# Rework of PSUM bank assignment and engine order in the last head's tail, with some reordering in the first layer

A Trainium2 kernel in raw Bass, reviewed for correctness before it was run.

## The reference

~~~python
import numpy as np
import jax
import jax.numpy as jnp
def _softmax(x, axis=-1):
    return jax.nn.softmax(x, axis=axis)
def _gelu(x):
    return jax.nn.gelu(x, approximate=True)
def _silu(x):
    return jax.nn.silu(x)
def _sigmoid(x):
    return jax.nn.sigmoid(x)
def _layernorm(x, axis=-1, eps=1e-05):
    m = jnp.mean(x, axis=axis, keepdims=True)
    v = jnp.var(x, axis=axis, keepdims=True)
    return (x - m) / jnp.sqrt(v + eps)
def _scatter_add(tgt, idx, src, axis=0):
    return tgt.at[idx].add(src)
def _segment_sum(src, seg, n):
    return jax.ops.segment_sum(src, seg, n)
kernel_name = 'mk_xattn_seq_d2_seqx_r4_3d58a9'
def setup_inputs(seed: int=0):
    np.random.seed(seed)
    _w = jnp.asarray
    def _rec_inputs():
        import jax
        import jax.numpy as jnp
        _rk = jax.random.key(seed)
        x = -0.0003929 + 0.9999 * jax.random.normal(jax.random.fold_in(_rk, 1), (2, 512, 256), jnp.float32)
        _lenS = 512 - jax.random.randint(jax.random.fold_in(_rk, 7), (2,), 0, max(1, 512 // 4) + 1, jnp.int32)
        _lenS2 = 1024 - jax.random.randint(jax.random.fold_in(_rk, 8), (2,), 0, max(1, 1024 // 4) + 1, jnp.int32)
        _ctx_768P = jax.random.normal(jax.random.fold_in(_rk, 11), (2, 16, 192), jnp.float32)
        _ctx_768c = jax.random.dirichlet(jax.random.fold_in(_rk, 511), 0.3 * jnp.ones((16,), jnp.float32), (2, 1024))
        _ctx_768t = jnp.einsum('bsk,bkd->bsd', _ctx_768c, _ctx_768P)
        _ctx_768t = _ctx_768t * jax.lax.rsqrt(jnp.mean(jnp.square(_ctx_768t)) + 1e-12) * 0.953939
        ctx_768 = -7.36909e-05 + 0.999899 * (_ctx_768t + 0.3 * jax.random.normal(jax.random.fold_in(_rk, 611), (2, 1024, 192), jnp.float32))
        _validS = jnp.arange(512)[None, :] < _lenS[:, None]
        _validS2 = jnp.arange(1024)[None, :] < _lenS2[:, None]
        _causal = jnp.tril(jnp.ones((512, 512), dtype=bool))
        mask_BxS2_if1 = jnp.where(jnp.ones((2, 1024), dtype=bool), 1, 0).astype(jnp.int32)
        return (x, ctx_768, mask_BxS2_if1)
    x, ctx_768, mask_BxS2_if1 = _rec_inputs()
    def _L0_xattn_setup():
        import jax, jax.numpy as jnp
        import numpy as np
        EPS = 1e-05
        def _layer_norm(x, gamma, beta):
            mu = jnp.mean(x, axis=-1, keepdims=True)
            var = jnp.mean(jnp.square(x - mu), axis=-1, keepdims=True)
            return (x - mu) * jax.lax.rsqrt(var + EPS) * gamma + beta
        key = jax.random.key(seed)
        ks = jax.random.split(key, 12)
        B, Nq, Nkv = (8, 512, 512)
        E, Q, KV = (256, 256, 192)
        def lin(k, fan_in, shape):
            bound = 1.0 / np.sqrt(fan_in)
            return jax.random.uniform(k, shape, jnp.float32, -bound, bound)
        return {'q_feat': jax.random.normal(ks[0], (B, Nq, Q), jnp.float32), 'kv_feat': jax.random.normal(ks[1], (B, Nkv, KV), jnp.float32), 'Wq': lin(ks[2], Q, (E, Q)), 'bq': lin(ks[3], Q, (E,)), 'Wk': lin(ks[4], KV, (E, KV)), 'bk': lin(ks[5], KV, (E,)), 'Wv': lin(ks[6], KV, (E, KV)), 'bv': lin(ks[7], KV, (E,)), 'Wd': lin(ks[8], E, (E, E)), 'bd': lin(ks[9], E, (E,)), 'g_q': jnp.ones((Q,), jnp.float32), 'be_q': jnp.zeros((Q,), jnp.float32), 'g_kv': jnp.ones((KV,), jnp.float32), 'be_kv': jnp.zeros((KV,), jnp.float32)}
    _L0_xattn_all = _L0_xattn_setup()
    _L0_xattn_in = {k: v for k, v in _L0_xattn_all.items() if k in ('Wq', 'bq', 'Wk', 'bk', 'Wv', 'bv', 'Wd', 'bd', 'g_q', 'be_q', 'g_kv', 'be_kv')}
    del _L0_xattn_all
    def _L1_xattn_setup():
        import jax, jax.numpy as jnp
        import numpy as np
        import math
        H = 8
        D = 256
        D_I = 256
        D_L = 192
        EPS = 1e-05
        key = jax.random.key(seed)
        ks = jax.random.split(key, 8)
        B, NQ, NK = (8, 196, 128)
        img_embed = jax.random.normal(ks[0], (B, NQ, D_I), dtype=jnp.float32)
        sent_embed = jax.random.normal(ks[1], (B, NK, D_L), dtype=jnp.float32)
        atten_mask = jnp.ones((B, NK), dtype=jnp.int32)
        Wq = jax.random.normal(ks[2], (D_I, H * D), dtype=jnp.float32) * (1.0 / math.sqrt(D_I))
        Wk = jax.random.normal(ks[3], (D_L, H * D), dtype=jnp.float32) * (1.0 / math.sqrt(D_L))
        Wv = jax.random.normal(ks[4], (D_L, H * D), dtype=jnp.float32) * (1.0 / math.sqrt(D_L))
        Wo = jax.random.normal(ks[5], (H * D, D_I), dtype=jnp.float32) * (1.0 / math.sqrt(H * D))
        gamma = jnp.ones((D_I,), dtype=jnp.float32)
        beta = jnp.zeros((D_I,), dtype=jnp.float32)
        return {'img_embed': img_embed, 'sent_embed': sent_embed, 'atten_mask': atten_mask, 'Wq': Wq, 'Wk': Wk, 'Wv': Wv, 'Wo': Wo, 'gamma': gamma, 'beta': beta}
    _L1_xattn_all = _L1_xattn_setup()
    _L1_xattn_in = {k: v for k, v in _L1_xattn_all.items() if k in ('Wq', 'Wk', 'Wv', 'Wo', 'gamma', 'beta')}
    del _L1_xattn_all
    return {'x': x, 'ctx_768': ctx_768, 'mask_BxS2_if1': mask_BxS2_if1, 'L0_xattn_Wq': _L0_xattn_in['Wq'], 'L0_xattn_bq': _L0_xattn_in['bq'], 'L0_xattn_Wk': _L0_xattn_in['Wk'], 'L0_xattn_bk': _L0_xattn_in['bk'], 'L0_xattn_Wv': _L0_xattn_in['Wv'], 'L0_xattn_bv': _L0_xattn_in['bv'], 'L0_xattn_Wd': _L0_xattn_in['Wd'], 'L0_xattn_bd': _L0_xattn_in['bd'], 'L0_xattn_g_q': _L0_xattn_in['g_q'], 'L0_xattn_be_q': _L0_xattn_in['be_q'], 'L0_xattn_g_kv': _L0_xattn_in['g_kv'], 'L0_xattn_be_kv': _L0_xattn_in['be_kv'], 'L1_xattn_Wq': _L1_xattn_in['Wq'], 'L1_xattn_Wk': _L1_xattn_in['Wk'], 'L1_xattn_Wv': _L1_xattn_in['Wv'], 'L1_xattn_Wo': _L1_xattn_in['Wo'], 'L1_xattn_gamma': _L1_xattn_in['gamma'], 'L1_xattn_beta': _L1_xattn_in['beta']}
def reference(x, ctx_768, mask_BxS2_if1, L0_xattn_Wq, L0_xattn_bq, L0_xattn_Wk, L0_xattn_bk, L0_xattn_Wv, L0_xattn_bv, L0_xattn_Wd, L0_xattn_bd, L0_xattn_g_q, L0_xattn_be_q, L0_xattn_g_kv, L0_xattn_be_kv, L1_xattn_Wq, L1_xattn_Wk, L1_xattn_Wv, L1_xattn_Wo, L1_xattn_gamma, L1_xattn_beta):
    import jax
    import jax.numpy as jnp
    def _L0_xattn_ref(q_feat, kv_feat, Wq, bq, Wk, bk, Wv, bv, Wd, bd, g_q, be_q, g_kv, be_kv):
        import jax, jax.numpy as jnp
        import numpy as np
        EPS = 1e-05
        def _layer_norm(x, gamma, beta):
            mu = jnp.mean(x, axis=-1, keepdims=True)
            var = jnp.mean(jnp.square(x - mu), axis=-1, keepdims=True)
            return (x - mu) * jax.lax.rsqrt(var + EPS) * gamma + beta
        qn = _layer_norm(q_feat, g_q, be_q)
        kvn = _layer_norm(kv_feat, g_kv, be_kv)
        q = jnp.einsum('bnq,eq->bne', qn, Wq) + bq
        k = jnp.einsum('bmk,ek->bme', kvn, Wk) + bk
        v = jnp.einsum('bmk,ek->bme', kvn, Wv) + bv
        scores = jnp.einsum('bne,bme->bnm', q, k)
        attn = jax.nn.softmax(scores, axis=-1)
        ctx = jnp.einsum('bnm,bme->bne', attn, v)
        hidden = jnp.einsum('bne,fe->bnf', ctx, Wd) + bd
        return q_feat + hidden
    def _L1_xattn_ref(img_embed, sent_embed, atten_mask, Wq, Wk, Wv, Wo, gamma, beta):
        import jax, jax.numpy as jnp
        import numpy as np
        import math
        H = 8
        D = 256
        D_I = 256
        D_L = 192
        EPS = 1e-05
        B = img_embed.shape[0]
        Q = (img_embed @ Wq).reshape(B, -1, H, D).transpose(0, 2, 1, 3)
        K = (sent_embed @ Wk).reshape(B, -1, H, D).transpose(0, 2, 1, 3)
        V = (sent_embed @ Wv).reshape(B, -1, H, D).transpose(0, 2, 1, 3)
        score = jnp.einsum('bhqd,bhkd->bhqk', Q, K) / math.sqrt(D)
        mask = (atten_mask != 0)[:, None, None, :]
        score = jnp.where(mask, score, -jnp.inf)
        attn = jax.nn.softmax(score, axis=-1)
        ctx = jnp.einsum('bhqk,bhkd->bqhd', attn, V).reshape(B, -1, H * D)
        out = ctx @ Wo + img_embed
        mu = jnp.mean(out, axis=-1, keepdims=True)
        var = jnp.var(out, axis=-1, keepdims=True)
        return (out - mu) * jax.lax.rsqrt(var + EPS) * gamma + beta
    x = _L0_xattn_ref(x, ctx_768, L0_xattn_Wq, L0_xattn_bq, L0_xattn_Wk, L0_xattn_bk, L0_xattn_Wv, L0_xattn_bv, L0_xattn_Wd, L0_xattn_bd, L0_xattn_g_q, L0_xattn_be_q, L0_xattn_g_kv, L0_xattn_be_kv)
    x = _L1_xattn_ref(x, ctx_768, mask_BxS2_if1, L1_xattn_Wq, L1_xattn_Wk, L1_xattn_Wv, L1_xattn_Wo, L1_xattn_gamma, L1_xattn_beta)
    return x
_drawn_inputs = setup_inputs
def setup_inputs(seed=0):
    import zlib
    import numpy as np
    out = dict(_drawn_inputs(seed))
    spreads = {'L0_xattn_g_q': (1.0, 0.2),
     'L0_xattn_be_q': (0.0, 0.306),
     'L0_xattn_g_kv': (1.0, 0.2),
     'L0_xattn_be_kv': (0.0, 0.275),
     'L1_xattn_gamma': (1.0, 0.2),
     'L1_xattn_beta': (0.0, 0.1)}
    factors = {'L0_xattn_bq': 4.167, 'L0_xattn_bk': 8.0, 'L0_xattn_bv': 2.795}
    for name, (base, spread) in spreads.items():
        noise = np.random.default_rng([zlib.crc32(name.encode()), seed]).standard_normal(out[name].shape)
        drawn = base * np.exp(spread * noise) if base else spread * noise
        out[name] = jnp.asarray(drawn.astype(out[name].dtype))
    for name, factor in factors.items():
        out[name] = (out[name] * factor).astype(out[name].dtype)
    return out
~~~

## The kernel before

This version passed the check below.

Parts that the change does not touch are left out, as marked.

~~~python
import concourse.bass as bass
from concourse import mybir
from concourse.alu_op_type import AluOpType as ALU
from contextlib import ExitStack
P = 128
BATCHES = 2
QUERIES = 512
KEYS = 1024
DIM = 256
CTX = 192
REM = CTX - P
HEADS = 8
QT = QUERIES // P
KT = KEYS // P
DT = DIM // P
BANK = 512
EPS = 1e-5
LN_TILES = KT + QT
CTX_HALF = KT // 2
CTX_ORDER = [*range(CTX_HALF, KT), *range(CTX_HALF)]
FIN_SHARED = QT // 2
BIG = 3.0e38
C_BQ, C_BK, C_BV, N_COLS = 0, 2, 4, 6
(PC_A0, PC_B0, PC_A1, PC_KA0, PC_KR0, PC_V00, PC_V01, PC_KA1, PC_KR1, PC_V10, PC_V11) = range(11)
HI_OF = {PC_A0: 1, PC_B0: 2, PC_A1: 3, PC_KA0: 4, PC_KR0: 5, PC_V00: 7, PC_V01: 9,
# ... lines 26 to 28 left out
CHUNKS = 6
X_CHUNKS = DT
def centred_no(b, t):
    return b * LN_TILES + (t - KT if t >= KT else QT + CTX_ORDER.index(t))
def slot_no(h, j):
    return 8 * h + (8 + j)
def task_no(h, j):
    if isinstance(h, int) and h == HEADS - 1 and j >= 6:
        return TASKS0 + 8 * h + (j - 4)
# ... lines 38 to 44 left out
def build(nc, x, context, mask, weights_a, weights_b, keys_t, vectors, rows, rows_kv, rows_q, identity, out):
    f32, f32r, i32 = mybir.dt.float32, mybir.dt.float32r, mybir.dt.int32
    ACT = mybir.ActivationFunctionType
    AX = mybir.AxisListType
# ... lines 49 to 51 left out
    with ExitStack() as stack:
        def sb(name, shape, dt=f32, on=stack):
            return on.enter_context(nc.sbuf_tensor(name, shape, dt))
        def sem(name):
            return stack.enter_context(nc.semaphore(name))
# ... lines 57 to 101 left out
        probs_t_lo.append(sb("probs_t_lo1", [P, KT, QUERIES], f32r))
        spread = b_full[:, :, :].rearrange("p k (n q) -> p (k n) q", q=P)
        outb = row_vecs[:, 0, :]
        finals = [probs, neg_scores]
        def ps(name, width):
            return stack.enter_context(nc.psum_tensor(name, [P, width], f32))
        ps_scores = ps("ps_scores", 2 * BANK)
        ps_turn = [ps(f"ps_turn{c}", BANK) for c in range(2)]
        ps_o = [ps(f"ps_o{c}", BANK) for c in range(2)]
        ps_out = ps("ps_out", BANK)
        ps_task = ps("ps_task", BANK)
        def out_bank(idx):
            if isinstance(idx, int) and idx < 8:
                return (ps_out, ps_task, ps_o[0], ps_o[1])[idx % 4][:, 0:DIM]
            if isinstance(idx, int) and idx >= 8 * HEADS:
                return (ps_out, ps_task, ps_scores, ps_scores[:, BANK:])[idx % 4][:, 0:DIM]
            return ps_out[:, 0:DIM]
        def task_bank(task):
            return ps_out if isinstance(task, int) and task < TASKS0 + 6 and task % 2 else ps_task
        vec_bank = ps_o[1]
        def chunk_bank(b, c):
            sides = [ps_scores[:, 0:BANK], ps_scores[:, BANK:2 * BANK]]
            if b == 0:
                return [ps_turn[0], ps_turn[1], sides[0], ps_o[0], sides[1], ps_o[1]][c]
            return [ps_o[0], ps_o[1], sides[0], sides[1], ps_turn[0], ps_turn[1]][c]
        ring_loaded = [sem(f"ring_loaded{r}") for r in range(2)]
        ctx_loaded = [sem(f"ctx_loaded{b}") for b in range(BATCHES)]
        x_loaded = [sem(f"x_loaded{b}") for b in range(BATCHES)]
        cols_loaded = sem("cols_loaded")
        ident_loaded = sem("ident_loaded")
        q_rows_loaded = sem("q_rows_loaded")
        kv_rows_loaded = sem("kv_rows_loaded")
        row_vecs_loaded = sem("row_vecs_loaded")
        mask_loaded = sem("mask_loaded")
        mask_made = sem("mask_made")
# ... lines 137 to 192 left out
        def _(sp):
# ... lines 194 to 201 left out
            sp.dma_start(row_vecs[:, :, :], rows.partition_broadcast(P)).then_inc(row_vecs_loaded, 16)
            def piece(k, src, dst=None):
                dst = ring[k % 2][:, :] if dst is None else dst
                sp.wait_ge(piece_split, k - 1)
# ... lines 206 to 327 left out
        def _(pe):
            def three(dst, left, right, start, stop):
# ... lines 330 to 332 left out
                return pe.matmul(dst, ll, rh, start=False, stop=stop)
            def absorb(task, m):
                dst = task_bank(task)[:, 0:DIM]
                for k in range(DT):
                    left, right = slice(k * DIM + m * P, k * DIM + (m + 1) * P), slice((DT + k) * DIM, (DT + k + 1) * DIM)
                    last = three(dst, (w_hi[:, left], w_lo[:, left]), (w_hi[:, right], w_lo[:, right]),
                                 k == 0, k == DT - 1)
                last.then_inc(task_done, 1)
            def queries(task, b, m):
                for k in range(DT):
                    s, mv = slice(m * P, (m + 1) * P), slice(b * QUERIES, (b + 1) * QUERIES)
                    last = three(task_bank(task)[:, :], (a_hi[:, k, s], a_lo[:, k, s]),
                                 (xt_hi[:, k, mv], xt_lo[:, k, mv]), k == 0, k == DT - 1)
                last.then_inc(task_done, 1)
            def scores(h, j):
                b, q = j // QT, slice((j % QT) * P, (j % QT + 1) * P)
                s = slot_no(h, j)
                if not (isinstance(s, int) and s == 0):
                    pe.wait_ge(min_made, s)
                passes = ((q_hi[b][:, 0, q], key_hi[b]), (q_hi[b][:, 0, q], key_lo[b]),
                          (q_lo[b][:, 0, q], key_hi[b]), (q_hi[b][:, 1, q], key_rem[b]),
                          (q_lo[b][:, 1, q], key_rem[b]))
                for i, (left, right) in enumerate(passes):
                    for half in range(2):
                        n = slice(half * BANK, (half + 1) * BANK)
                        last = pe.matmul(ps_scores[:, n], left, right[:, n],
                                         start=(i == 0), stop=(i == len(passes) - 1))
                last.then_inc(scored, 1)
            def turn_probs(h, j):
                s = slot_no(h, j)
                for c in range(2):
                    if c == 0:
                        pe.wait_ge(exped, s + 1)
                    if not (isinstance(s, int) and s == 0):
                        pe.wait_ge(pt_split, 2 * s + (c - 1))
                    for k in range(4):
                        kt = 4 * c + k
                        last = pe.transpose(ps_turn[c][:, k * P:(k + 1) * P],
                                            probs[:, kt * P:(kt + 1) * P], ident[:, :])
                    last.then_inc(probs_turned, 1)
            def values(h, b, c):
                if c == 0:
                    s = slot_no(h, b * QT)
                    pe.wait_ge(pt_split, 2 * s + 2 * QT)
                    if not (isinstance(s, int) and s == 0):
                        pe.wait_ge(o_split, 4 * h + (4 + 2 * b))
                hi, lo = probs_t_hi[b], probs_t_lo[b]
                for kt in (2 * c, 2 * c + 1):
                    first, end = kt == 0, kt == KT - 1
                    pe.matmul(ps_o[0][:, :], val_hi[b][:, kt, :], hi[:, kt, :], start=first, stop=False)
                    pe.matmul(ps_o[0][:, :], val_hi[b][:, kt, :], lo[:, kt, :], start=False, stop=False)
                    pe.matmul(ps_o[0][:, :], val_lo[b][:, kt, :], hi[:, kt, :], start=False, stop=end)
                    pe.matmul(ps_o[1][:, :], val_rem[b][:, kt, :], hi[:, kt, :], start=first, stop=False)
                    last = pe.matmul(ps_o[1][:, :], val_rem[b][:, kt, :], lo[:, kt, :], start=False, stop=end)
                last.then_inc(valued, 1)
            def project(h, j):
                s = slot_no(h, j)
                q = slice((j % QT) * P, (j % QT + 1) * P)
                first, is_last = j % QT == 0, isinstance(s, int) and s >= 8 * HEADS
                if first:
                    pe.wait_ge(o_split, 4 * h + (4 + 2 * (j // QT) + 2) - (1 if is_last and j > 0 else 0))
                    if j == 0:
                        if isinstance(h, int) and h == -1:
                            pe.wait_ge(task_free, T_B0b + 1)
                        else:
                            pe.wait_ge(b_split, h + 1)
                if isinstance(s, int) and s < 8:
                    if s == 0:
                        pe.wait_ge(task_free, T_A1b + 1)
                    elif s >= QT:
                        pe.wait_ge(added, s - (QT - 1))
                elif is_last:
                    if s == 8 * HEADS + 2:
                        pe.wait_ge(min_made, 8 * (HEADS + 1))
                    pe.wait_ge(added, s if j == 0 else s - (QT - 1) if j >= QT else 8 * HEADS)
                else:
                    pe.wait_ge(added, s)
                dst = out_bank(s)
                for k in range(2):
                    if first and is_last and j > 0 and k == 1:
                        pe.wait_ge(o_split, 4 * h + (4 + 2 * (j // QT) + 2))
                    if k == 0:
                        three(dst, (o_hi[:, 0, q], o_lo[:, 0, q]), (b_hi[:, 0, :], b_lo[:, 0, :]), True, False)
                    else:
                        pe.matmul(dst, o_hi[:, 1, q], b_hi[:, 1, :], start=False, stop=False)
                        last = pe.matmul(dst, o_lo[:, 1, q], b_lo[:, 1, :], start=False, stop=True)
                last.then_inc(projected, 1)
            def turn_y(b):
                pe.wait_ge(added, QT * (b + 1))
                for c in range(DT):
                    for t in range(QT):
                        last = pe.transpose(ps_o[c][:, t * P:(t + 1) * P],
                                            resid[:, b * QT + t, c * P:(c + 1) * P], ident[:, :])
                    last.then_inc(y_turned, 1)
            def turn_chunk(b, c):
                i = CHUNKS * b + c
                if c < X_CHUNKS:
# ... lines 430 to 438 left out
                if b == 0 and c == CHUNKS - 1:
                    pe.wait_ge(task_free, T_VEC + 1)
                if b and c == 0:
                    pe.wait_ge(chunk_split, CHUNKS)
                elif b and c == 2:
                    pe.wait_ge(min_made, QT)
                elif b and c == 4:
                    pe.wait_ge(pt_split, 2 * QT)
                dst = chunk_bank(b, c)
                for t in range(4):
                    last = pe.transpose(dst[:, t * P:(t + 1) * P], src[t], ident[:, :])
                last.then_inc(chunk_turned, 1)
            def free(task):
                if task >= 2:
                    pe.wait_ge(task_free, task - 1)
            pe.wait_ge(spread_made, DT)
            pe.wait_ge(ring_loaded[0], 16)
# ... lines 456 to 465 left out
            for n in range(3):
                for k in range(DT):
                    left = spread[:, k, :] if n == 2 else raw[:, (DT + k) * DIM + n * P:(DT + k) * DIM + (n + 1) * P]
                    last = pe.matmul(vec_bank[:, n:n + 1], left, cols[:, C_BQ + k:C_BQ + k + 1],
                                     start=(k == 0), stop=(k == DT - 1))
            last.then_inc(task_done, 1)
            for c in range(X_CHUNKS, CHUNKS):
                turn_chunk(0, c)
            pe.wait_ge(chunk_split, X_CHUNKS)
            pe.wait_ge(task_free, T_VEC + 1)
            queries(T_Q0, 0, 0)
            queries(T_Q0b, 0, 1)
            pe.wait_ge(task_free, T_Q0b + 1)
            pe.wait_ge(chunk_split, CHUNKS)
            scores(-1, 0)
            pe.wait_ge(piece_split, PC_B0 + 1)
# ... lines 482 to 488 left out
            for k in range(DT):
                last = pe.matmul(ps_out[:, 0:DIM], spread[:, DT + k, :], raw[:, (DT + k) * DIM:(DT + k + 1) * DIM],
                                 start=(k == 0), stop=(k == DT - 1))
            last.then_inc(task_done, 1)
            scores(-1, 2)
            turn_probs(-1, 1)
            scores(-1, 3)
            turn_probs(-1, 2)
            turn_chunk(1, 0)
            turn_chunk(1, 1)
            turn_probs(-1, 3)
            pe.wait_ge(chunk_split, CHUNKS + X_CHUNKS)
            for m in range(2):
                free(T_Q1 + m)
                queries(T_Q1 + m, 1, m)
            pe.wait_ge(vals0_split, 2)
            for c in range(QT):
                values(-1, 0, c)
                if c == 1:
                    turn_chunk(1, 2)
                if c == 2:
                    for n in range(3, CHUNKS):
                        turn_chunk(1, n)
            pe.wait_ge(task_free, T_Q1b + 1)
            pe.wait_ge(chunk_split, 2 * CHUNKS)
            scores(-1, 4)
            pe.wait_ge(piece_split, PC_A1 + 1)
            absorb(T_A1, 0)
            absorb(T_A1b, 1)
            scores(-1, 5)
            turn_probs(-1, 4)
            for t in range(QT):
                project(-1, t)
            scores(-1, 6)
            turn_probs(-1, 5)
            turn_y(0)
            scores(-1, 7)
            turn_probs(-1, 6)
            pe.wait_ge(y_split, DT)
            pe.wait_ge(task_free, T_A1b + 1)
            queries(T_QH, 0, 0)
            queries(T_QHb, 0, 1)
            turn_probs(-1, 7)
            def first_body():
                for j in range(2 * QT):
                    if j > 0:
                        turn_probs(0, j - 1)
                    if j == 0:
                        pe.wait_ge(piece_split, PC_KR0 + 1)
                        pe.wait_ge(task_free, T_QHb + 1)
                    if j == 3:
                        turn_y(1)
                    if j == QT:
                        pe.wait_ge(piece_split, pieces_a(0))
                        pe.wait_ge(task_free, task_no(0, 1))
                        absorb(task_no(0, 2), 0)
                        pe.wait_ge(piece_split, PC_V11 + 1)
                        pe.wait_ge(task_free, task_no(0, 2))
                    scores(0, j)
                    if j == 0:
# ... lines 549 to 560 left out
                    if j == 5:
                        pe.wait_ge(task_free, task_no(0, 4))
                        queries(task_no(0, 4), 0, 0)
                    if j >= 6:
                        if j == 6:
                            pe.wait_ge(piece_split, pieces_b(0))
                        pe.wait_ge(task_free, task_no(0, j))
                        absorb(task_no(0, j), j - 6)
                    if j >= QT:
                        values(0, 0, j - QT)
                    if j == 4:
                        absorb(task_no(0, 3), 1)
                    if j == 5:
                        queries(task_no(0, 5), 0, 1)
            def body(h):
                last_head = isinstance(h, int) and h == HEADS - 1
                for j in range(2 * QT):
                    b = j // QT
                    if j > 0:
                        turn_probs(h, j - 1)
                    else:
                        turn_probs(h - 1, 2 * QT - 1)
                    if j % QT == 0:
                        pe.wait_ge(task_free, task_no(h, -2 if j == 0 else 2))
                    scores(h, j)
                    if not (last_head and 2 <= j < 6):
                        pe.wait_ge(task_free, task_no(h, j))
                        if j < 2:
                            queries(None, 1, j)
                        elif j < 4:
                            if j == 2:
                                pe.wait_ge(piece_split, pieces_a(h))
                            absorb(None, j - 2)
                        elif j < 6:
                            queries(None, 0, j - 4)
                        else:
                            if j == 6:
                                pe.wait_ge(piece_split, pieces_b(h))
                            absorb(None, j - 6)
                    if b == 1:
                        values(h, 0, j - QT)
                    else:
                        values(h - 1, 1, j)
                    if not (last_head and j == 2 * QT - 1):
                        project(h - 1, j)
            first_body()
            with pe.Fori(1, HEADS - 1) as h:
                body(h)
            body(HEADS - 1)
            turn_probs(HEADS - 1, 2 * QT - 1)
            project(HEADS - 2, 2 * QT - 1)
            for c in range(QT):
                values(HEADS - 1, 1, c)
                if c == 0:
                    for t in range(QT):
                        project(HEADS - 1, t)
            for c in range(QT):
                project(HEADS - 1, QT + c)
        @block.scalar
        def _(act):
            act.dma_start(cols[:, :], vectors).then_inc(cols_loaded, 16)
            act.dma_start(ident[:, :], identity).then_inc(ident_loaded, 16)
            def exp(h, j):
                s = slot_no(h, j)
                if not (isinstance(s, int) and s == 0):
                    act.wait_ge(probs_turned, 2 * s)
                act.wait_ge(min_made, s + 1)
                act.activation(probs[:, :], neg_scores[:, :], ACT.Exp, bias=row_min[:, j:j + 1],
                               scale=-1.0, accum_out=row_sum[:, j:j + 1]).then_inc(exped, 1)
            def round_probs(h, j):
                s, b = slot_no(h, j), j // QT
                if j % QT == 0 and not (isinstance(s, int) and s < 8):
                    act.wait_ge(valued, s - 4)
                q = slice((j % QT) * P, (j % QT + 1) * P)
                for c in range(2):
                    act.wait_ge(probs_turned, 2 * s + (c + 1))
                    act.activation(probs_t_hi[b][:, 4 * c:4 * c + 4, q],
                                   ps_turn[c][:, :].rearrange("p (k q) -> p k q", k=4), ACT.Copy)\
                        .then_inc(pt_hi_made, 1)
            def round_outputs(h, b):
                s = slot_no(h, b * QT)
                act.wait_ge(valued, s + 4)
                if not (isinstance(s, int) and s == 0):
                    act.wait_ge(projected, s)
                for k in range(2):
                    act.activation(o_hi[:, k, :], ps_o[k][:, :], ACT.Copy).then_inc(o_hi_made, 1)
                act.activation(o_lo[REM:P, 1, :], ps_o[1][0:REM, :], ACT.Copy).then_inc(o_hi_made, 1)
            def round_a(task, m, scale):
                act.wait_ge(task_done, task + 1)
                act.activation(a_hi[:, m, :], task_bank(task)[:, 0:DIM], ACT.Copy, scale=scale).then_inc(task_hi, 1)
            def round_b(task, m):
                act.wait_ge(task_done, task + 1)
                if m == 1:
                    act.activation(b_lo[0:REM, 1, :], task_bank(task)[0:REM, 0:DIM], ACT.Copy).then_inc(b_above, 1)
                act.activation(b_hi[:, m, :], task_bank(task)[:, 0:DIM], ACT.Copy).then_inc(task_hi, 1)
            def round_queries(task, b, m, layer):
                act.wait_ge(task_done, task + 1)
                if layer:
                    act.activation(q_hi[b][:, m, :], task_bank(task)[:, :], ACT.Copy).then_inc(task_hi, 1)
                else:
                    act.activation(q_hi[b][:, m, :], task_bank(task)[:, :], ACT.Identity,
                                   bias=vec[:, m:m + 1]).then_inc(task_hi, 1)
            def keep_b(task, m):
                act.wait_ge(task_done, task + 1)
                act.activation(b_full[:, m, :], ps_task[:, 0:DIM], ACT.Copy).then_inc(task_free, 1)
            def round_weights(loaded, r):
                act.wait_ge(ring_loaded[r], loaded)
                act.activation(w_hi[:, :], ring[r][:, :], ACT.Copy).then_inc(piece_hi, 1)
            def round_keys(k, b):
                act.wait_ge(scored, 4 * (b + 1))
                act.wait_ge(ring_loaded[k % 2], 16 * (k // 2 + 1))
                act.activation(key_hi[b][:, :], ring[k % 2][:, :], ACT.Copy).then_inc(piece_hi, 1)
                k += 1
                act.wait_ge(ring_loaded[k % 2], 16 * (k // 2 + 1))
                act.activation(key_rem[b][:, :], ring[k % 2][:, :], ACT.Copy).then_inc(piece_hi, 1)
            def round_values(k, b):
                act.wait_ge(valued, 4 * (b + 1))
                for g in range(2):
                    src = ring[(k + g) % 2][:, 0:CTX * KT // 2].rearrange("p (t l) -> p t l", l=CTX)
                    t = slice(g * KT // 2, (g + 1) * KT // 2)
                    act.wait_ge(ring_loaded[(k + g) % 2], 16 * ((k + g) // 2 + 1))
                    act.activation(val_hi[b][:, t, :], src[:, :, 0:P], ACT.Copy).then_inc(piece_hi, 1)
                    act.activation(val_rem[b][:, t, 0:REM], src[:, :, P:CTX], ACT.Copy).then_inc(piece_hi, 1)
            def scale_tiles(b, tiles, rstds):
                act.wait_ge(rstd_made, rstds)
                for t in tiles:
                    n = b * LN_TILES + t
                    dst = kvn[b][:, t, 0:CTX] if t < KT else xn[:, b * QT + t - KT, :]
                    act.wait_ge(centred, centred_no(b, t) + 1)
                    act.activation(dst, dst, ACT.Copy, scale=rstd[:, n:n + 1]).then_inc(scaled, 1)
            def double_context(b, half):
                t = slice(half * CTX_HALF, (half + 1) * CTX_HALF)
                act.wait_ge(ctx_normed[half], CTX_HALF * (b + 1))
                act.activation(kvn[b][:, t, CTX:2 * P], kvn[b][:, t, P:CTX], ACT.Copy).then_inc(doubled, 1)
            def round_chunk(b, c):
                if c < X_CHUNKS:
                    dst = xt_hi[:, c, b * QUERIES:(b + 1) * QUERIES]
                else:
                    half, f = (c - X_CHUNKS) // 2, (c - X_CHUNKS) % 2
                    dst = (key_rem if f else key_hi)[b][:, half * BANK:(half + 1) * BANK]
                act.wait_ge(chunk_turned, CHUNKS * b + c + 1)
                act.activation(dst, chunk_bank(b, c)[:, 0:BANK], ACT.Copy).then_inc(chunk_rounded, 1)
            def round_vals0(b):
                act.activation(val_hi[b][:, :, :], kvn[b][:, :, 0:P], ACT.Copy).then_inc(vals0_hi, 1)
                act.activation(val_rem[b][:, :, 0:REM], kvn[b][:, :, P:CTX], ACT.Copy).then_inc(vals0_hi, 1)
            def round_y(b):
                for c in range(DT):
# ... lines 708 to 798 left out
            def body(h):
                last_head = isinstance(h, int) and h == HEADS - 1
                for j in range(2 * QT):
                    if j > 0:
                        round_probs(h, j - 1)
                    else:
                        round_probs(h - 1, 2 * QT - 1)
                    exp(h, j)
                    if not (last_head and 2 <= j < 6):
                        task = task_no(h, j)
                        if j < 2:
                            round_queries(task, 1, j, 1)
                        elif j < 4:
                            round_a(task, j - 2, -1.0 / 16)
                        elif j < 6:
                            round_queries(task, 0, j - 4, 1)
                        else:
                            if j == 6:
                                act.wait_ge(b_split, h)
                            keep_b(task, j - 6)
                    if j == 1 and not last_head:
                        act.wait_ge(task_done, task_no(h, 0))
                        round_weights(16 * h + 16 * (PC_V11 // 2 + 1), 1)
                    if j == 3:
                        act.wait_ge(task_done, task_no(h, 4) if not last_head else TASKS0 + 8 * h + 2)
                        round_weights(16 * h + 16 * (PC_V11 // 2 + 2), 0)
                        round_outputs(h - 1, 1)
                    if j == 2 * QT - 1:
                        if last_head:
                            round_probs(h, j)
                        round_outputs(h, 0)
            first_body()
            with act.Fori(1, HEADS - 1) as h:
                body(h)
            body(HEADS - 1)
            def scale_finals(b):
                act.wait_ge(fin_rstd, b + 1)
                for t in range(FIN_SHARED):
                    n = b * QT + t
                    act.wait_ge(fin_centred, n + 1)
                    act.activation(finals[b][:, t * DIM:(t + 1) * DIM], resid[:, n, :], ACT.Copy,
                                   scale=rstd[:, n:n + 1]).then_inc(fin_scaled, 1)
            scale_finals(0)
            round_outputs(HEADS - 1, 1)
            scale_finals(1)
        @block.vector
        def _(dve):
            def invert(j):
                dve.reciprocal(row_inv[:, j:j + 1], row_sum[:, j:j + 1]).then_inc(inv_made, 1)
            def minimum(h, j, layer):
                s, b = slot_no(h, j), j // QT
                if not (isinstance(s, int) and s == 0):
# ... lines 851 to 856 left out
                if layer:
                    dve.wait_ge(mask_made, 2)
                    dve.tensor_tensor_reduce(
                        out=neg_scores[:, :], in0=ps_scores[:, :], in1=mask_bias[:, b, :], scale=1.0, scalar=BIG,
                        op0=ALU.add, op1=ALU.min, accum_out=row_min[:, j:j + 1]).then_inc(min_made, 1)
                else:
                    dve.wait_ge(shift_made, b + 1)
                    dve.tensor_scalar(neg_scores[:, :], ps_scores[:, :], neg_shift[:, j:j + 1], None,
                                      ALU.add, ALU.min, accum_out=row_min[:, j:j + 1]).then_inc(min_made, 1)
            def split_probs(h, j):
                s, b = slot_no(h, j), j // QT
                q = slice((j % QT) * P, (j % QT + 1) * P)
                for c in range(2):
                    dve.wait_ge(pt_hi_made, 2 * s + (c + 1))
                    dve.tensor_tensor(probs_t_lo[b][:, 4 * c:4 * c + 4, q],
                                      ps_turn[c][:, :].rearrange("p (k q) -> p k q", k=4),
                                      probs_t_hi[b][:, 4 * c:4 * c + 4, q].bitcast(f32), ALU.subtract)\
                        .then_inc(pt_split, 1)
            def split_outputs(h, b):
                n3 = 6 * h + (6 + 3 * b)
                dve.wait_ge(o_hi_made, n3 + 1)
                dve.tensor_tensor(o_lo[:, 0, :], ps_o[0][:, :], o_hi[:, 0, :].bitcast(f32), ALU.subtract)\
                    .then_inc(o_split, 1)
                dve.wait_ge(o_hi_made, n3 + 3)
                dve.tensor_tensor(o_lo[0:REM, 1, :], ps_o[1][0:REM, :], o_hi[0:REM, 1, :].bitcast(f32), ALU.subtract)\
                    .then_inc(o_split, 1)
            def split_a(task, m, scale):
                dve.wait_ge(task_hi, hi_before(task) + 1)
                dve.scalar_tensor_tensor(a_lo[:, m, :], task_bank(task)[:, 0:DIM], scale,
                                         a_hi[:, m, :].bitcast(f32), ALU.mult, ALU.subtract).then_inc(task_free, 1)
            def split_b0(task, m):
                rows_of = slice(m * REM, P)
                dve.wait_ge(task_hi, hi_before(task) + 1)
                dve.tensor_tensor(b_lo[rows_of, m, :], task_bank(task)[rows_of, 0:DIM],
                                  b_hi[rows_of, m, :].bitcast(f32), ALU.subtract).then_inc(task_free, 1)
            def split_queries(task, b, m, layer):
                dve.wait_ge(task_hi, hi_before(task) + 1)
                hi = q_hi[b][:, m, :].bitcast(f32)
                if layer:
                    dve.tensor_tensor(q_lo[b][:, m, :], task_bank(task)[:, :], hi, ALU.subtract).then_inc(task_free, 1)
                else:
                    dve.scalar_tensor_tensor(q_lo[b][:, m, :], task_bank(task)[:, :], vec[:, m:m + 1], hi,
                                             ALU.add, ALU.subtract).then_inc(task_free, 1)
            def hi_before(task):
                return task - (1 if task > T_VEC else 0) - (1 if task > T_OUTB else 0)
# ... lines 902 to 908 left out
            def add(h, j):
# ... lines 910 to 916 left out
                dve.scalar_tensor_tensor(resid[:, j, :], out_bank(s), row_inv[:, j:j + 1], resid[:, j, :],
                                         ALU.mult, ALU.add).then_inc(added, 1)
            def ln_stats(b, first, end, loaded):
                dve.wait_ge(loaded, 16)
                for t in range(first, end):
# ... lines 922 to 929 left out
                n = slice(b * LN_TILES + first, b * LN_TILES + end)
                dve.wait_ge(moments_made, done + end - first)
                dve.tensor_scalar(var_eps[:, n], moments[:, n, 1], EPS, None, ALU.add).then_inc(var_made, 1)
            def ln_centre(b, tiles):
                for t in tiles:
# ... lines 935 to 949 left out
            def split_chunk(b, c):
                src = chunk_bank(b, c)
                dve.wait_ge(chunk_rounded, CHUNKS * b + c + 1)
                if c < X_CHUNKS:
                    q = slice(b * QUERIES, (b + 1) * QUERIES)
# ... lines 955 to 962 left out
                else:
                    dve.tensor_tensor(key_rem[b][REM:P, n], src[REM:P, 0:BANK], key_rem[b][REM:P, n].bitcast(f32),
                                      ALU.subtract).then_inc(chunk_split, 1)
            def shift(b):
                halves = "p (n q) -> p n q"
# ... lines 968 to 977 left out
                dve.wait_ge(shift_summed, QT * (b + 1))
                dve.tensor_scalar(neg_shift[:, t], neg_shift[:, t], vec[:, 2:3], None, ALU.add).then_inc(shift_made, 1)
            def split_y(b):
                q = slice(b * QUERIES, (b + 1) * QUERIES)
# ... lines 982 to 999 left out
            split_a(T_A0b, 1, -1.0)
            dve.wait_ge(task_done, T_VEC + 1)
            dve.tensor_scalar(vec[:, :], vec_bank[:, 0:3], -1.0, None, ALU.mult).then_inc(vec_made, 1)
            dve.tensor_scalar(neg_w_row[:, :], vec_bank[:, DIM:2 * DIM], -1.0, None, ALU.mult).then_inc(task_free, 1)
            for c in range(2, CHUNKS):
                split_chunk(0, c)
            split_queries(T_Q0, 0, 0, 0)
            split_queries(T_Q0b, 0, 1, 0)
            dve.wait_ge(task_free, T_VEC + 1)
            shift(0)
            minimum(-1, 0, 0)
            ln_stats(1, KT, LN_TILES, x_loaded[1])
            split_b0(T_B0, 0)
            split_b0(T_B0b, 1)
            minimum(-1, 1, 0)
            ln_centre(1, x_token_tiles)
            split_probs(-1, 0)
            dve.wait_ge(row_vecs_loaded, 16)
            dve.wait_ge(task_done, T_OUTB + 1)
            dve.tensor_tensor(outb, ps_out[:, 0:DIM], outb, ALU.add).then_inc(outb_made, 1)
            dve.wait_ge(outb_made, 1)
            dve.engine_nop().then_inc(task_free, 1)
            minimum(-1, 2, 0)
            split_probs(-1, 1)
            minimum(-1, 3, 0)
            split_probs(-1, 2)
            split_chunk(1, 0)
            split_chunk(1, 1)
            split_probs(-1, 3)
            ln_stats(1, 0, KT, ctx_loaded[1])
            ln_centre(1, CTX_ORDER)
            split_queries(T_Q1, 1, 0, 0)
            split_queries(T_Q1b, 1, 1, 0)
            ln_scale_context(1)
            shift(1)
            for c in range(2, CHUNKS):
                split_chunk(1, c)
            dve.wait_ge(shift_made, 2)
# ... lines 1038 to 1056 left out
            dve.wait_ge(mask_made, 1)
            dve.tensor_scalar(mask_bias[:, :, :], mask_bias[:, :, :], 10.0, None, ALU.mult).then_inc(mask_made, 1)
            split_probs(-1, 7)
            invert(7)
            def split_task(h, j):
# ... lines 1062 to 1066 left out
                if j in (2, 3):
                    dve.scalar_tensor_tensor(a_lo[:, j - 2, :], bank[:, 0:DIM], -1.0 / 16,
                                             a_hi[:, j - 2, :].bitcast(f32), ALU.mult, ALU.subtract)\
                        .then_inc(task_free, 1)
                else:
                    b, m = (1, j) if j < 2 else (0, j - 4)
                    dve.tensor_tensor(q_lo[b][:, m, :], bank[:, :], q_hi[b][:, m, :].bitcast(f32),
                                      ALU.subtract).then_inc(task_free, 1)
            HI0 = hi_before(TASKS0)
            def first_body():
# ... lines 1077 to 1091 left out
            def body(h):
                last_head = isinstance(h, int) and h == HEADS - 1
                for j in range(2 * QT):
# ... lines 1095 to 1099 left out
                    if j == 0:
                        dve.wait_ge(projected, 8 * h)
                        dve.wait_ge(task_free, task_no(h, 0))
                        split_b(h)
                    if j < (2 if last_head else 6):
# ... lines 1105 to 1146 left out
def kernel(x, ctx_768, mask_BxS2_if1, L0_xattn_Wq, L0_xattn_bq, L0_xattn_Wk, L0_xattn_bk, L0_xattn_Wv,
# ... lines 1148 to 1181 left out
    args = [nc.dram_tensor(k, v.shape, mybir.dt.from_np(v.dtype), kind="ExternalInput").ap()
            for k, v in arrays.items()]
    out = nc.dram_tensor("out_0", (BATCHES * QUERIES, DIM), mybir.dt.float32, kind="ExternalOutput").ap()
# ... lines 1185 to 1188 left out
~~~

## The change

The change shortens the kernel's tail. The last head's second-batch value products go into the two idle score banks, so they do not have to wait for `ps_o` to drain, and its projections use `ps_out`, `ps_task` and the two transpose banks. The last `absorb` moves behind `turn_probs` and `project`, with `round_probs` and the weight rounding moved earlier on the scalar engine to match. In the first layer, `split_probs(-1, 0)` and `minimum(-1, 2, 0)` run earlier on the vector engine, and the second batch's context chunks are turned together after the third value step.

~~~diff
--- before.py
+++ after.py
@@ -113,12 +113,16 @@
         def out_bank(idx):
             if isinstance(idx, int) and idx < 8:
                 return (ps_out, ps_task, ps_o[0], ps_o[1])[idx % 4][:, 0:DIM]
             if isinstance(idx, int) and idx >= 8 * HEADS:
-                return (ps_out, ps_task, ps_scores, ps_scores[:, BANK:])[idx % 4][:, 0:DIM]
+                return (ps_out, ps_task, ps_turn[0], ps_turn[1])[idx % 4][:, 0:DIM]
             return ps_out[:, 0:DIM]
         def task_bank(task):
             return ps_out if isinstance(task, int) and task < TASKS0 + 6 and task % 2 else ps_task
+        def value_banks(h, b):
+            if isinstance(h, int) and h == HEADS - 1 and b == 1:
+                return [ps_scores[:, 0:BANK], ps_scores[:, BANK:2 * BANK]]
+            return ps_o
         vec_bank = ps_o[1]
         def chunk_bank(b, c):
             sides = [ps_scores[:, 0:BANK], ps_scores[:, BANK:2 * BANK]]
             if b == 0:
@@ -373,18 +377,20 @@
             def values(h, b, c):
                 if c == 0:
                     s = slot_no(h, b * QT)
                     pe.wait_ge(pt_split, 2 * s + 2 * QT)
-                    if not (isinstance(s, int) and s == 0):
+                    if isinstance(h, int) and h == HEADS - 1 and b == 1:
+                        pe.wait_ge(min_made, 8 * (HEADS + 1))
+                    elif not (isinstance(s, int) and s == 0):
                         pe.wait_ge(o_split, 4 * h + (4 + 2 * b))
-                hi, lo = probs_t_hi[b], probs_t_lo[b]
+                hi, lo, (o0, o1) = probs_t_hi[b], probs_t_lo[b], value_banks(h, b)
                 for kt in (2 * c, 2 * c + 1):
                     first, end = kt == 0, kt == KT - 1
-                    pe.matmul(ps_o[0][:, :], val_hi[b][:, kt, :], hi[:, kt, :], start=first, stop=False)
-                    pe.matmul(ps_o[0][:, :], val_hi[b][:, kt, :], lo[:, kt, :], start=False, stop=False)
-                    pe.matmul(ps_o[0][:, :], val_lo[b][:, kt, :], hi[:, kt, :], start=False, stop=end)
-                    pe.matmul(ps_o[1][:, :], val_rem[b][:, kt, :], hi[:, kt, :], start=first, stop=False)
-                    last = pe.matmul(ps_o[1][:, :], val_rem[b][:, kt, :], lo[:, kt, :], start=False, stop=end)
+                    pe.matmul(o0[:, :], val_hi[b][:, kt, :], hi[:, kt, :], start=first, stop=False)
+                    pe.matmul(o0[:, :], val_hi[b][:, kt, :], lo[:, kt, :], start=False, stop=False)
+                    pe.matmul(o0[:, :], val_lo[b][:, kt, :], hi[:, kt, :], start=False, stop=end)
+                    pe.matmul(o1[:, :], val_rem[b][:, kt, :], hi[:, kt, :], start=first, stop=False)
+                    last = pe.matmul(o1[:, :], val_rem[b][:, kt, :], lo[:, kt, :], start=False, stop=end)
                 last.then_inc(valued, 1)
             def project(h, j):
                 s = slot_no(h, j)
                 q = slice((j % QT) * P, (j % QT + 1) * P)
@@ -401,10 +407,10 @@
                         pe.wait_ge(task_free, T_A1b + 1)
                     elif s >= QT:
                         pe.wait_ge(added, s - (QT - 1))
                 elif is_last:
-                    if s == 8 * HEADS + 2:
-                        pe.wait_ge(min_made, 8 * (HEADS + 1))
+                    if s == 8 * HEADS:
+                        pe.wait_ge(task_free, TASKS0 + 8 * HEADS - 4)
                     pe.wait_ge(added, s if j == 0 else s - (QT - 1) if j >= QT else 8 * HEADS)
                 else:
                     pe.wait_ge(added, s)
                 dst = out_bank(s)
@@ -503,12 +509,10 @@
                 queries(T_Q1 + m, 1, m)
             pe.wait_ge(vals0_split, 2)
             for c in range(QT):
                 values(-1, 0, c)
-                if c == 1:
-                    turn_chunk(1, 2)
                 if c == 2:
-                    for n in range(3, CHUNKS):
+                    for n in range(X_CHUNKS, CHUNKS):
                         turn_chunk(1, n)
             pe.wait_ge(task_free, T_Q1b + 1)
             pe.wait_ge(chunk_split, 2 * CHUNKS)
             scores(-1, 4)
@@ -582,9 +586,9 @@
                         turn_probs(h - 1, 2 * QT - 1)
                     if j % QT == 0:
                         pe.wait_ge(task_free, task_no(h, -2 if j == 0 else 2))
                     scores(h, j)
-                    if not (last_head and 2 <= j < 6):
+                    if not (last_head and (2 <= j < 6 or j == 7)):
                         pe.wait_ge(task_free, task_no(h, j))
                         if j < 2:
                             queries(None, 1, j)
                         elif j < 4:
@@ -608,8 +612,10 @@
                 body(h)
             body(HEADS - 1)
             turn_probs(HEADS - 1, 2 * QT - 1)
             project(HEADS - 2, 2 * QT - 1)
+            pe.wait_ge(task_free, task_no(HEADS - 1, 7))
+            absorb(None, 1)
             for c in range(QT):
                 values(HEADS - 1, 1, c)
                 if c == 0:
                     for t in range(QT):
@@ -641,11 +647,12 @@
                 s = slot_no(h, b * QT)
                 act.wait_ge(valued, s + 4)
                 if not (isinstance(s, int) and s == 0):
                     act.wait_ge(projected, s)
+                banks = value_banks(h, b)
                 for k in range(2):
-                    act.activation(o_hi[:, k, :], ps_o[k][:, :], ACT.Copy).then_inc(o_hi_made, 1)
-                act.activation(o_lo[REM:P, 1, :], ps_o[1][0:REM, :], ACT.Copy).then_inc(o_hi_made, 1)
+                    act.activation(o_hi[:, k, :], banks[k][:, :], ACT.Copy).then_inc(o_hi_made, 1)
+                act.activation(o_lo[REM:P, 1, :], banks[1][0:REM, :], ACT.Copy).then_inc(o_hi_made, 1)
             def round_a(task, m, scale):
                 act.wait_ge(task_done, task + 1)
                 act.activation(a_hi[:, m, :], task_bank(task)[:, 0:DIM], ACT.Copy, scale=scale).then_inc(task_hi, 1)
             def round_b(task, m):
@@ -814,19 +821,20 @@
                             round_queries(task, 0, j - 4, 1)
                         else:
                             if j == 6:
                                 act.wait_ge(b_split, h)
+                            if last_head and j == 7:
+                                round_probs(h, j)
                             keep_b(task, j - 6)
                     if j == 1 and not last_head:
                         act.wait_ge(task_done, task_no(h, 0))
                         round_weights(16 * h + 16 * (PC_V11 // 2 + 1), 1)
+                    if j == (2 if last_head else 3):
+                        act.wait_ge(task_done, TASKS0 + 8 * h + 2 if last_head else task_no(h, 4))
+                        round_weights(16 * h + 16 * (PC_V11 // 2 + 2), 0)
                     if j == 3:
-                        act.wait_ge(task_done, task_no(h, 4) if not last_head else TASKS0 + 8 * h + 2)
-                        round_weights(16 * h + 16 * (PC_V11 // 2 + 2), 0)
                         round_outputs(h - 1, 1)
                     if j == 2 * QT - 1:
-                        if last_head:
-                            round_probs(h, j)
                         round_outputs(h, 0)
             first_body()
             with act.Fori(1, HEADS - 1) as h:
                 body(h)
@@ -872,14 +880,15 @@
                                       ps_turn[c][:, :].rearrange("p (k q) -> p k q", k=4),
                                       probs_t_hi[b][:, 4 * c:4 * c + 4, q].bitcast(f32), ALU.subtract)\
                         .then_inc(pt_split, 1)
             def split_outputs(h, b):
+                banks = value_banks(h, b)
                 n3 = 6 * h + (6 + 3 * b)
                 dve.wait_ge(o_hi_made, n3 + 1)
-                dve.tensor_tensor(o_lo[:, 0, :], ps_o[0][:, :], o_hi[:, 0, :].bitcast(f32), ALU.subtract)\
+                dve.tensor_tensor(o_lo[:, 0, :], banks[0][:, :], o_hi[:, 0, :].bitcast(f32), ALU.subtract)\
                     .then_inc(o_split, 1)
                 dve.wait_ge(o_hi_made, n3 + 3)
-                dve.tensor_tensor(o_lo[0:REM, 1, :], ps_o[1][0:REM, :], o_hi[0:REM, 1, :].bitcast(f32), ALU.subtract)\
+                dve.tensor_tensor(o_lo[0:REM, 1, :], banks[1][0:REM, :], o_hi[0:REM, 1, :].bitcast(f32), ALU.subtract)\
                     .then_inc(o_split, 1)
             def split_a(task, m, scale):
                 dve.wait_ge(task_hi, hi_before(task) + 1)
                 dve.scalar_tensor_tensor(a_lo[:, m, :], task_bank(task)[:, 0:DIM], scale,
@@ -1011,16 +1020,16 @@
             ln_stats(1, KT, LN_TILES, x_loaded[1])
             split_b0(T_B0, 0)
             split_b0(T_B0b, 1)
             minimum(-1, 1, 0)
+            split_probs(-1, 0)
             ln_centre(1, x_token_tiles)
-            split_probs(-1, 0)
+            minimum(-1, 2, 0)
             dve.wait_ge(row_vecs_loaded, 16)
             dve.wait_ge(task_done, T_OUTB + 1)
             dve.tensor_tensor(outb, ps_out[:, 0:DIM], outb, ALU.add).then_inc(outb_made, 1)
             dve.wait_ge(outb_made, 1)
             dve.engine_nop().then_inc(task_free, 1)
-            minimum(-1, 2, 0)
             split_probs(-1, 1)
             minimum(-1, 3, 0)
             split_probs(-1, 2)
             split_chunk(1, 0)
~~~

## The check

The check is the build for the chip, then a run in the instruction-level simulator with its race detector on. The run must end, and the outputs must be finite and agree with the reference within bounds. The ways it can end:

A. it passes
B. a data race: two accesses to the same memory (SBUF, PSUM or DRAM) that nothing orders, a PSUM bank conflict among them
C. a semaphore race: a wait that different increments can meet, or an increment or clear that is not ordered with a wait and can change what the wait sees
D. deadlock or hang: instructions wait on each other for ever, whether the build finds the cycle, the simulator stops, or the run times out
E. NaN or inf turns up in an output or on the way
F. wrong values: finite, but they differ from the reference by more than the check allows
G. a read of memory that was never written or still holds another tile's data, or an access out of bounds
H. the build refuses the kernel: no space, an operand or instruction that the hardware rules do not allow, or a check of the builder such as low-precision accumulation
I. the chip stops the program with an error

## The review, before the run

Slots are `8*h + 8 + j`, so the last head owns 64 to 71. A full run gives `min_made` = 72 and `pt_split` = 144.

**Score banks as value banks.** `values(7, 1, 0)` overwrites `ps_scores`. Its last reader is `minimum(7, 7)`, and the new `pe.wait_ge(min_made, 8 * (HEADS + 1))` waits for 72, which is all of them. The removed `o_split` wait guarded only `ps_o`, which this call no longer writes. `round_outputs` and `split_outputs` take their source from the same `value_banks(h, b)`. DVE still waits for `n3 + 1` and `n3 + 3`, so ACT and DVE never read one bank together. The Trainium skill's PSUM page makes simultaneous access to a bank and quadrant an error. The `isinstance(h, int) and h == HEADS - 1` test keeps loop trips, and `values(6, 1, j)`, on `ps_o`.

**Transpose banks as projection banks.** `project(7, 2)` and `project(7, 3)` write `ps_turn`. PE has already passed `values(7, 1, 0)`, which waits for `pt_split` at 2·68 + 8 = 144. DVE's last split waits for `pt_hi_made`, so ACT's reads are covered too. Reuse by slots 68 to 71 waits for `added` at 65 to 68, one per bank. `add` uses the same `out_bank`.

**`ps_task` for slot 65.** The last head has four tasks, the last being `TASKS0 + 59`. `task_free` therefore reaches `TASKS0 + 60`, which is exactly `TASKS0 + 8 * HEADS - 4`. The DVE and ACT increments are serialised by PE's own wait before each task.

**Moved `absorb`.**
- PE now runs `turn_probs(7,7)`, `project(6,7)`, wait for `TASKS0 + 59`, `absorb`, `values(7,1,0)`.
- ACT runs `exp(7,7)`, `round_probs(7,7)`, `keep_b`, `round_outputs(7,0)`.
- `round_probs` needs only the turn, which precedes `absorb`. `keep_b` needs `absorb`.
- `project(6,7)` needs `added` 63. `round_outputs(7,0)` already waited for `projected` 64, so that dependency is not new.
- The final `split_b` rewrites `b_hi`, which `project(6,7)` reads, so it had to come after that projection before the change too. No cycle appears.

**Weight rounding at j = 2.** The wait for `task_done` at `TASKS0 + 58` covers the two query tasks PE issued at j = 0 and 1. It also covers head 6's absorbs, the last readers of `w_hi`. The ring load is gated by `piece_split` of earlier pieces, all split before this point. The order of `piece_hi` increments is unchanged.

**`valued` running ahead.** It may reach 69 before ACT's wait for 68. One engine increments it in order, so this is harmless.

**Chunk turn delayed.** `turn_chunk(1, 2)` follows `values(-1, 0, 2)`. The value steps after c = 0 have no waits, so the delay cannot block. `min_made` 4 and `pt_split` 8 still guard the banks.

**DVE order in the first layer.** This deserves the least trust, because ACT's matching sequence is not shown.
- `minimum(-1, 2, 0)` needs `scores(-1, 2)`. PE issues that after the `T_OUTB` matmul, but PE does not wait for that task's release there. `scores(-1, 2)` itself needs only `min_made` 2.
- `exp(-1, 1)` needs `probs_turned` 2 and `min_made` 2, both available.
- `ps_out` stays protected because `free(T_Q1b)` waits for the `T_OUTB` release.
- `split_probs(-1, 0)` now precedes `ln_centre(1, x_token_tiles)`. It would hang only if ACT placed `scale_tiles` for those tiles, which waits for `centred`, ahead of `round_probs(-1, 0)`. The x chunks are not turned until after `turn_probs(-1, 2)`, and the visible pattern is `round_probs` then `exp`, so that ACT order is unlikely.

Slicing an AP again, as in `o0[:, :]`, matches existing use of `chunk_bank`. Shapes and arithmetic are unchanged, each output still fits one bank, and the accumulation flags are untouched.

Chances: A 82%, B 4%, C 2%, D 9%, E 0.5%, F 1%, G 0.5%, H 0.5%, I 0.5%.

Forecast: A

## The result

The version passed the check.

## Which parts matter

Each of these was run through the same check:

- the change without its part at lines 377 to 406 (from `if not (isinstance(s, int) and s == 0):`) of the kernel before: gave wrong values ("output 0 (2, 512, 256): relative error 1.179e-01 (under 2e-2 is asked for); farthest at (1, 261, 159): -2.038776397705078 for -1.1624345779418945")
- the change without its part at lines 612 to 647 (from `for c in range(QT):`) of the kernel before: deadlocked ("DeadlockException: Deadlock detected! / simulate(): machine quiescent with 14 timeline(s) still parked — deadlock: /   core 0 I-118: parked on SemWait { wait: SyncWait { sync_type: semaphore, id: 167, ant_name: Some("fin_made0"), wait_mode: sem_ge_imm, wait_value: Some(2), wait_reg: None }, receive_overhead_ns: 0 }")
- the change without its part at lines 818 to 828 (from `keep_b(task, j - 6)`) of the kernel before: passed the check

## Why

Two of the riskiest places are decided by runs with a part left out. The third such run shows a part that the result does not need.

**One choice of value banks on three engines.** `value_banks(h, b)` sends head 7, batch 1 to the two halves of `ps_scores`. PE, ACT and DVE must all agree on this.

The first run put PE's `values` back on `ps_o` and kept the new banks in `round_outputs` and `split_outputs`. It also undid the changed wait in `project`. ACT and DVE then read `ps_scores`, which `values` had not written. The code explains finite, wrong numbers: what was left there was the last scores. The farthest element is (1, 261, 159), in the batch this call serves.

**Overwriting the scores.** `values(7, 1, 0)` is guarded by `pe.wait_ge(min_made, 8 * (HEADS + 1))`, which is 72. Head 7 holds slots 64 to 71, so 72 means `minimum(7, 7)`, the last reader, has finished. The same order also follows from the printed code in another way: PE has by then passed `turn_probs(7, 7)`, which waits for `exped` 72, and `exp(7, 7)` waits for `min_made` 72. The new wait therefore states an order that already holds (a smaller number was not run).

**Projections between value steps.** Four projections are issued after `values(7, 1, 0)` and before `values(7, 1, 1)`, while the sums in `ps_scores` are still open. `out_bank` therefore had to leave `ps_scores`: slots 66 and 67 now go to `ps_turn[0]` and `ps_turn[1]`. With the old banks, a `start=True` matmul would have landed on columns 0 to 255 of an open sum (not run). The Trainium skill's page "PSUM — Partial Sum Buffer" says such a matmul overwrites its output and clears the written-bits of the bank over the quadrants it writes.

The transpose banks are free by then. `pe.wait_ge(pt_split, 2 * s + 2 * QT)` with s = 68 asks for 144, the count after DVE's last split. DVE splits only after ACT's `pt_hi_made`, so ACT's reads are covered too.

**The moved `absorb`.** The body now skips it for `j == 7` of the last head. It is issued after `turn_probs(7, 7)` and `project(6, 7)`.

The second run left out the reissue, along with ACT's new banks. It deadlocked. In code order ACT's `keep_b` for task `TASKS0 + 59` waits for `task_done` at `TASKS0 + 60`. The only `absorb` that could supply that count no longer existed. PE, further on, stops in `project(7, 0)`: its first wait asks for `o_split` 34, which needs ACT's `round_outputs(7, 0)`, issued after `keep_b`. The later wait there, for `task_free` at `TASKS0 + 60`, lacks `keep_b`'s increment as well. The parked wait that the tool names, on `fin_made0`, lies in code that is left out, so its link to this chain is inferred.

With `absorb` present there is no cycle. `turn_probs(7, 7)` needs `exp(7, 7)`, which ACT issues before `keep_b`. `round_outputs(7, 0)` needs `projected` 64, and `project(6, 7)` supplies it before `absorb`.

**ACT's order in the tail.** The third run restored the old places of `round_probs(7, 7)` and of the last weight rounding, and passed. Both orders therefore pass this check with the moved `absorb`. That part is not needed for correctness.

**What is not settled.** The new `task_free` wait at slot 64 was removed only together with the `values` change. That run ended with a report of wrong values, not of a race. So the earlier waits in `project` may already give the same order: `pe.wait_ge(b_split, h + 1)` through DVE, or the `o_split` wait through `round_outputs(7, 0)`, which ACT issues after `keep_b`. The wait alone was not run. The first-layer reorder on DVE and the later `turn_chunk(1, 2)` were not left out separately. Among the runs, the passes of the whole version and of the third run, which both contain them, vouch for them.

## On a chip

PE may now write `ps_scores` while ACT and DVE still drain `ps_o`, which is safe only because the banks differ and the waits hold. The Trainium skill's page "PSUM — Partial Sum Buffer" says the chip does not arbitrate a clash on one bank and quadrant but raises an error. No chip run is shown, and nothing shown measures whether the tail became shorter.

## The review in hindsight

The forecast was right. Two steps decided it. One checked that `round_outputs` and `split_outputs` "take their source from the same `value_banks(h, b)`" as PE; the first run broke that agreement and got wrong values. The other laid out PE's and ACT's orders around the moved `absorb` and noted that "`keep_b` needs `absorb`"; the second run removed it and deadlocked.

The place given least trust was the first-layer DVE order, because ACT's sequence there is left out. The pass clears that worry. The review called the new `ps_task` wait exact in count but did not ask whether an earlier wait in `project` already implied it; the first run hints at that without settling it.

It also did not say that the earlier `round_probs` and weight rounding were optional, which the third run showed.

## What to carry to other kernels

When one case of an accumulator moves to another PSUM bank, change its producer and every consumer through one shared choice: moving the readers alone gave finite, wrong values, not a race report. When an instruction that raises a counted semaphore is moved, find both the place that skips it and the place that issues it again; a missing increment can leave a later wait on that count short. A reorder on one engine may be harmless either way, as the ACT reorder was here, so separate what correctness needs from what is only order.
